# Column order of the broadcast destination-score row that feeds the per-row softmax maximum

A Trainium2 kernel in raw Bass, reviewed for correctness before it was run.

## The reference

~~~python
import numpy as np
import jax
import jax.numpy as jnp
def _softmax(x, axis=-1):
    return jax.nn.softmax(x, axis=axis)
def _gelu(x):
    return jax.nn.gelu(x, approximate=True)
def _silu(x):
    return jax.nn.silu(x)
def _sigmoid(x):
    return jax.nn.sigmoid(x)
def _layernorm(x, axis=-1, eps=1e-05):
    m = jnp.mean(x, axis=axis, keepdims=True)
    v = jnp.var(x, axis=axis, keepdims=True)
    return (x - m) / jnp.sqrt(v + eps)
def _scatter_add(tgt, idx, src, axis=0):
    return tgt.at[idx].add(src)
def _segment_sum(src, seg, n):
    return jax.ops.segment_sum(src, seg, n)
kernel_name = 'mk_adj_resnorm_d4_adj_r2_c228e2'
def setup_inputs(seed: int=0):
    np.random.seed(seed)
    _w = jnp.asarray
    def _rec_inputs():
        import jax
        import jax.numpy as jnp
        _gk = jax.random.key(seed)
        x = -9.806e-05 + 1 * jax.random.normal(jax.random.fold_in(_gk, 1), (4096, 64), jnp.float32)
        _a = jax.random.bernoulli(jax.random.fold_in(_gk, 2), 0.000976562, (4096, 4096))
        _a = jnp.logical_or(_a, jnp.swapaxes(_a, -1, -2))
        _a = jnp.logical_or(_a, jnp.eye(4096, dtype=bool))
        adj = _a.astype(jnp.int32)
        return (x, adj)
    x, adj = _rec_inputs()
    def _L0_gnn_setup():
        import jax, jax.numpy as jnp
        import numpy as np
        ALPHA = 0.2
        NEG_BIG = -9000000000000000.0
        key = jax.random.key(seed)
        k1, k2, k3, k4, k5 = jax.random.split(key, 5)
        N, M, F_in, F_out = (4096, 4096, 64, 64)
        item_embs = jax.random.normal(k1, (N, F_in), dtype=jnp.float32)
        entity_embs = jax.random.normal(k2, (M, F_in), dtype=jnp.float32)
        adj = jax.random.randint(k3, (N, M), 0, 2, dtype=jnp.int32)
        W = jax.random.normal(k4, (F_in, F_out), dtype=jnp.float32)
        a = jax.random.normal(k5, (2 * F_out, 1), dtype=jnp.float32)
        return {'item_embs': item_embs, 'entity_embs': entity_embs, 'adj': adj, 'W': W, 'a': a}
    _L0_gnn_all = _L0_gnn_setup()
    _L0_gnn_in = {k: v for k, v in _L0_gnn_all.items() if k in ('entity_embs', 'W', 'a')}
    del _L0_gnn_all
    def _L1_gnn_setup():
        import jax, jax.numpy as jnp
        import numpy as np
        ALPHA = 0.2
        NEG_INF = -9000000000000000.0
        key = jax.random.key(seed)
        k1, k2, k3, k4 = jax.random.split(key, 4)
        N, F_IN, F_OUT = (512, 64, 64)
        h = jax.random.normal(k1, (N, F_IN), dtype=jnp.float32)
        adj = jax.random.randint(k2, (N, N), 0, 2, dtype=jnp.int32)
        lim_W = 1.414 * np.sqrt(6.0 / (F_IN + F_OUT))
        W = jax.random.uniform(k3, (F_IN, F_OUT), minval=-lim_W, maxval=lim_W, dtype=jnp.float32)
        lim_a = 1.414 * np.sqrt(6.0 / (2 * F_OUT + 1))
        a = jax.random.uniform(k4, (2 * F_OUT, 1), minval=-lim_a, maxval=lim_a, dtype=jnp.float32)
        return {'h': h, 'adj': adj, 'W': W, 'a': a}
    _L1_gnn_all = _L1_gnn_setup()
    _L1_gnn_in = {k: v for k, v in _L1_gnn_all.items() if k in ('W', 'a')}
    del _L1_gnn_all
    def _L2_gnn_setup():
        import jax, jax.numpy as jnp
        import numpy as np
        N = 4096
        D = 64
        NEG_INF = -9000000000000000.0
        LEAKY_SLOPE = 0.01
        key = jax.random.key(seed)
        k1, k2, k3 = jax.random.split(key, 3)
        h = jax.random.normal(k1, (N, D), dtype=jnp.float32)
        adj = jax.random.randint(k2, (N, N), 0, 2, dtype=jnp.int32)
        bound = float(np.sqrt(6.0 / (2 * D + 1)))
        a = jax.random.uniform(k3, (2 * D, 1), dtype=jnp.float32, minval=-bound, maxval=bound)
        return {'h': h, 'adj': adj, 'a': a}
    _L2_gnn_all = _L2_gnn_setup()
    _L2_gnn_in = {k: v for k, v in _L2_gnn_all.items() if k in ('a',)}
    del _L2_gnn_all
    def _L3_gnn_setup():
        import jax, jax.numpy as jnp
        import numpy as np
        ALPHA = 0.2
        MASK_VAL = -9000000000000000.0
        key = jax.random.key(seed)
        k1, k2, k3 = jax.random.split(key, 3)
        N, D = (4096, 64)
        h = jax.random.normal(k1, (N, D), dtype=jnp.float32)
        adj = jax.random.randint(k2, (N, N), 0, 2, dtype=jnp.int32)
        a = jax.random.normal(k3, (2 * D, 1), dtype=jnp.float32) * (1.414 / np.sqrt(D))
        return {'h': h, 'adj': adj, 'a': a}
    _L3_gnn_all = _L3_gnn_setup()
    _L3_gnn_in = {k: v for k, v in _L3_gnn_all.items() if k in ('a',)}
    del _L3_gnn_all
    return {'x': x, 'adj': adj, 'L0_gnn_entity_embs': _L0_gnn_in['entity_embs'], 'L0_gnn_W': _L0_gnn_in['W'], 'L0_gnn_a': _L0_gnn_in['a'], 'L1_gnn_W': _L1_gnn_in['W'], 'L1_gnn_a': _L1_gnn_in['a'], 'L2_gnn_a': _L2_gnn_in['a'], 'L3_gnn_a': _L3_gnn_in['a']}
def reference(x, adj, L0_gnn_entity_embs, L0_gnn_W, L0_gnn_a, L1_gnn_W, L1_gnn_a, L2_gnn_a, L3_gnn_a):
    import jax
    import jax.numpy as jnp
    def _L0_gnn_ref(item_embs, entity_embs, adj, W, a):
        import jax, jax.numpy as jnp
        import numpy as np
        ALPHA = 0.2
        NEG_BIG = -9000000000000000.0
        F_out = W.shape[1]
        Wh = item_embs @ W
        We = entity_embs @ W
        a1 = a[:F_out, 0]
        a2 = a[F_out:, 0]
        scores = (Wh @ a1)[:, None] + (We @ a2)[None, :]
        e = jnp.where(scores > 0, scores, ALPHA * scores)
        e = jnp.where(adj > 0, e, NEG_BIG)
        attention = jax.nn.softmax(e, axis=1)
        entity_emb_weighted = attention @ entity_embs
        h_prime = entity_emb_weighted + item_embs
        return jax.nn.elu(h_prime)
    def _L1_gnn_ref(h, adj, W, a):
        import jax, jax.numpy as jnp
        import numpy as np
        ALPHA = 0.2
        NEG_INF = -9000000000000000.0
        F_OUT = W.shape[1]
        Wh = h @ W
        a1, a2 = (a[:F_OUT, 0], a[F_OUT:, 0])
        e = (Wh @ a1)[:, None] + (Wh @ a2)[None, :]
        e = jax.nn.leaky_relu(e, negative_slope=ALPHA)
        scores = jnp.where(adj > 0, e, jnp.float32(NEG_INF))
        attention = jax.nn.softmax(scores, axis=1)
        h_prime = attention @ Wh
        return jax.nn.elu(h_prime)
    def _L2_gnn_ref(h, adj, a):
        import jax, jax.numpy as jnp
        import numpy as np
        N = 4096
        D = 64
        NEG_INF = -9000000000000000.0
        LEAKY_SLOPE = 0.01
        a1 = a[:D, 0]
        a2 = a[D:, 0]
        src = h @ a1
        dst = h @ a2
        e = src[:, None] + dst[None, :]
        e = jnp.where(e > 0, e, LEAKY_SLOPE * e)
        e = jnp.where(adj > 0, e, NEG_INF)
        attention = jax.nn.softmax(e, axis=1)
        h_prime = attention @ h
        return h_prime
    def _L3_gnn_ref(h, adj, a):
        import jax, jax.numpy as jnp
        import numpy as np
        ALPHA = 0.2
        MASK_VAL = -9000000000000000.0
        D = h.shape[1]
        wh1 = h @ a[:D, :]
        wh2 = h @ a[D:, :]
        e = wh1 + wh2.T
        e = jnp.where(e > 0, e, ALPHA * e)
        scores = jnp.where(adj > 0, e, MASK_VAL)
        attention = jax.nn.softmax(scores, axis=1)
        h_prime = attention @ h
        return jax.nn.relu(h_prime)
    x = _layernorm(x + _L0_gnn_ref(x, L0_gnn_entity_embs, adj, L0_gnn_W, L0_gnn_a), axis=-1)
    x = _layernorm(x + _L1_gnn_ref(x, adj, L1_gnn_W, L1_gnn_a), axis=-1)
    x = _layernorm(x + _L2_gnn_ref(x, adj, L2_gnn_a), axis=-1)
    x = _layernorm(x + _L3_gnn_ref(x, adj, L3_gnn_a), axis=-1)
    return x
_drawn_inputs = setup_inputs
def setup_inputs(seed=0):
    import zlib
    import numpy as np
    out = dict(_drawn_inputs(seed))
    spreads = {}
    factors = {}
    for name, (base, spread) in spreads.items():
        noise = np.random.default_rng([zlib.crc32(name.encode()), seed]).standard_normal(out[name].shape)
        drawn = base * np.exp(spread * noise) if base else spread * noise
        out[name] = jnp.asarray(drawn.astype(out[name].dtype))
    for name, factor in factors.items():
        out[name] = (out[name] * factor).astype(out[name].dtype)
    return out
~~~

## The kernel before

This version produced NaN or inf:

~~~text
NonfiniteError: dt.float32@U_set:[[2048, 128], [1, 512]]_acted has 1 nonfinite elements, 0.00152587890625%
~~~

~~~python
from contextlib import ExitStack
import concourse.bass as bass
from concourse import mybir
ALU = mybir.AluOpType
ACT = mybir.ActivationFunctionType
AX = mybir.AxisListType
F32 = mybir.dt.float32
BF16 = mybir.dt.bfloat16
U8 = mybir.dt.uint8
I32 = mybir.dt.int32
RMAX = bass.bass_isa.ReduceOp.max
P = 128
SLOPE = (0.2, 0.2, 0.01, 0.2)
ELU, NONE, RELU = "elu", "none", "relu"
OUTPUT = (ELU, ELU, NONE, RELU)
EPS = 1e-5
TINY = 1e-38
MAGIC = float(0x5F3759DF)
def build(nc, x, adj, ent, W0, a0, W1, a1, a2, a3, out):
    N, F = x.shape
    NB = N // P
    SB = 4
    NS = NB // SB
    CW = SB * P
    F1 = F + 1
    RING = 4
    CHUNK = 1024
    NCH = N // CHUNK
    LAYERS = 4
    ctx = ExitStack()
    with ctx:
        def sb(name, shape, dt):
            return ctx.enter_context(nc.sbuf_tensor(name, shape, dt))
        def ps(name):
            return ctx.enter_context(nc.psum_tensor(name, [P, 512], F32))
        def sem(name):
            return ctx.enter_context(nc.semaphore(name))
        h = [sb("h0", [P, NB, F1], F32), sb("h1", [P, NB, F1], F32)]
        agg = sb("agg", [P, NB, F1], F32)
        tmp = sb("tmp", [P, NB, F1], F32)
        identf = sb("identf", [P, P], F32)
        identb = sb("identb", [P, P], BF16)
        onesf = sb("onesf", [P, P], F32)
        picks = sb("picks", [65, P], BF16)
        wmat = sb("wmat", [F, 2, F], F32)
        acol = sb("acol", [F, LAYERS, 2], F32)
        arep = sb("arep", [F, P], F32)
        wt = sb("wt", [F, 2, F], F32)
        wrow = sb("wrow", [P, LAYERS, 2, F], F32)
        E = sb("E", [F1, 2, F1], F32)
        colsum = sb("colsum", [F1, P], F32)
        meanrow = sb("meanrow", [P, F1], F32)
        scol = sb("scol", [P, NB], F32)
        dcol = sb("dcol", [P, NB], F32)
        ycol = sb("ycol", [P, NB], F32)
        st = sb("st", [P, 8, NB], F32)
        ext = sb("ext", [P, 4], F32)
        exta = sb("exta", [P, 4], F32)
        drow = sb("drow", [P, N], F32)
        nat = sb("nat", [P, 2, SB, N], BF16)
        junk = sb("junk", [P, CHUNK], BF16)
        rmax = sb("rmax", [P, SB, NCH], F32)
        sm = sb("sm", [P, 8, SB], F32)
        diag = sb("diag", [P, 2, SB, P], F32)
        xrow = sb("xrow", [P, CW], F32)
        s2hi = sb("s2hi", [65, CW], BF16)
        s2r = sb("s2r", [65, CW], F32)
        s2mid = sb("s2mid", [65, CW], BF16)
        s2rows = sb("s2rows", [65, CW], BF16)
        U = sb("U", [P, RING, CW], F32)
        stg = sb("stg", [P, 2, NB, CW], U8)
        numT = sb("numT", [F1, CW], F32)
        Wp = [ps(f"Wp{i}") for i in range(RING)]
        acc = ps("acc")
        rowp = [ps("rowp0"), ps("rowp1")]
        natp = ps("natp")
        maskT = nc.dram_tensor("maskT", [NB, P, N], U8, kind="Internal").ap()
        loaded = sem("loaded")
        consts = sem("consts")
        setup_pe = sem("setup_pe")
        setup_dve = sem("setup_dve")
        setup_act = sem("setup_act")
        hready = sem("hready")
        stored = sem("stored")
        out_ready = sem("out_ready")
        adj_v = adj.rearrange("(p b) j -> b p j", b=NB)
        nat_j = nat[:, :, :, :].rearrange("p h k (j b) -> p h k b j", b=NB)
        x_v = x.rearrange("(p b) f -> p b f", b=NB)
        ent_v = ent.rearrange("(p b) f -> p b f", b=NB)
        out_v = out.rearrange("(p b) f -> p b f", b=NB)
        mask_v = maskT.rearrange("b p i -> p b i")
        L = []
        for l in range(LAYERS):
            L.append({n: sem(f"{n}_{l}") for n in (
                "ext_ready", "ext_all", "diag_d", "drow_mm", "drow_ok", "cs_mm", "cs_ok", "mr_mm", "mr_ok",
                "landed0", "landed1", "landed2", "landed3", "landed4", "landed5", "landed6", "landed7",
                "binned", "diag_ok", "rows_mm", "rows_ev", "res_ok", "rows_ok", "turned", "saved",
                "w_full", "u_full", "p_full", "acc_full", "numt_ok", "nat_mm", "agg_ok",
                "elu_in", "elu_out", "layer")})
        block = ctx.enter_context(nc.Block())
        def src(l):
            return 1 if l == 0 else (l + 1) % 2
        def res(l):
            return 0 if l == 0 else (l + 1) % 2
        def dst(l):
            return 0 if l == 0 else l % 2
        @block.sync
        def _(sp):
            sp.dma_start(h[0][:, :, 0:F], x_v).then_inc(loaded, 16)
            sp.dma_start(h[1][:, :, 0:F], ent_v).then_inc(loaded, 16)
            sp.dma_start(wmat[:, 0, :], W0).then_inc(loaded, 16)
            sp.dma_start(wmat[:, 1, :], W1).then_inc(loaded, 16)
            for l, a in enumerate((a0, a1, a2, a3)):
                for t in range(2):
                    sp.dma_start(acol[:, l, t:t + 1], a[F * t:F * t + F, :]).then_inc(loaded, 16)
            for l in range(LAYERS):
                S = L[l]
                with sp.Fori(0, N - 2 * CW + 1, 2 * CW) as i0:
                    for half in range(2):
                        sp.wait_ge(S["saved"], i0 + (half + 1) * CW)
                        sp.dma_start(mask_v[:, :, bass.ds(i0 + half * CW, CW)], stg[:, half]).then_inc(stored, 16)
            sp.wait_ge(L[LAYERS - 1]["layer"], 1)
            sp.dma_start(out_v, h[dst(LAYERS - 1)][:, :, 0:F]).then_inc(out_ready, 16)
            sp.wait_ge(out_ready, 16)
            sp.wait_ge(stored, 16 * NS * LAYERS)
        @block.gpsimd
        def _(pool):
            nc.gpsimd.memset(identf[:], 0.0).then_inc(consts, 1)
            pool.wait_ge(consts, 1)
            nc.gpsimd.affine_select(out=identf[:], in_=identf[:], compare_op=ALU.not_equal, fill=1.0, base=0,
                                    pattern=[[-1, P]], channel_multiplier=1).then_inc(consts, 1)
            for l in range(LAYERS):
                S = L[l]
                def load(s, half):
                    for k in range(SB):
                        pool.dma_start(nat[:, half, k, :], adj_v[s * SB + k]).then_inc(
                            S[f"landed{half * SB + k}"], 16)
                if l:
                    pool.wait_ge(L[l - 1]["layer"], 1)
                load(0, 0)
                pool.wait_ge(S["ext_ready"], 1)
                nc.gpsimd.partition_all_reduce(exta[:, 0:2], ext[:, 0:2], P, RMAX).then_inc(S["ext_all"], 1)
                with pool.Fori(0, NS // 2) as J:
                    pool.wait_ge(S["turned"], J * 2 * NB)
                    load(J * 2 + 1, 1)
                    pool.wait_ge(S["turned"], J * 2 * NB + NB)
                    load((J * 2 + 2) % NS, 0)
        @block.tensor
        def _(pe):
            pe.wait_ge(setup_dve, 1)
            for m in range(2):
                nc.tensor.matmul(rowp[0][0:F, F * m:F * m + F], wmat[:, m, :], identf[0:F, 0:F],
                                 start=True, stop=True).then_inc(setup_pe, 1)
            for l in range(LAYERS):
                for t in range(2):
                    n = 2 * l + t
                    pe.wait_ge(setup_dve, 2 + n)
                    rhs = wt[:, l, :] if l < 2 else identf[0:F, 0:F]
                    nc.tensor.matmul(rowp[1][:, 0:F], arep[:, :], rhs, start=True, stop=True).then_inc(setup_pe, 1)
            for l in range(LAYERS):
                S = L[l]
                V = h[src(l)]
                e = E[:, 1 if l == 1 else 0, :]
                pe.wait_ge(hready, l + 1)
                for b in range(NB):
                    mm = nc.tensor.matmul(natp[0:F1, 0:P], V[:, b, :], onesf[:, :], start=(b == 0), stop=(b == NB - 1))
                mm.then_inc(S["cs_mm"], 1)
                pe.wait_ge(S["cs_ok"], 1)
                nc.tensor.matmul(natp[:, 0:F1], colsum[:, :], e, start=True, stop=True).then_inc(S["mr_mm"], 1)
                for c in range(N // CW):
                    pe.wait_ge(S["diag_d"], c + 1)
                    if c >= 2:
                        pe.wait_ge(S["drow_ok"], c - 1)
                    nc.tensor.matmul(rowp[c % 2][:, :], onesf[:, :], diag[:, c % 2], start=True, stop=True).then_inc(
                        S["drow_mm"], 1)
                with pe.Fori(0, NS // 2) as J:
                    for half in range(2):
                        s = J * 2 + half
                        pe.wait_ge(S["diag_ok"], s + 1)
                        for q in range(2):
                            mm = nc.tensor.matmul(rowp[q][:, :], onesf[:, :], diag[:, q], start=True, stop=True)
                        mm.then_inc(S["rows_mm"], 1)
                        pe.wait_ge(S["binned"], s * SB + SB)
                        for t in range(NB + 3):
                            if t < NB:
                                for k in range(SB):
                                    mm = nc.tensor.matmul(Wp[t % RING][:, P * k:P * k + P], nat_j[:, half, k, t, :],
                                                          identb[:, :], start=(k == 0), stop=True,
                                                          skip_group_check=True)
                                mm.then_inc(S["turned"], 1)
                            if 0 <= t - 1 < NB:
                                if t == 1:
                                    pe.wait_ge(S["rows_ok"], s + 1)
                                pe.wait_ge(S["saved"], (s * NB + t) * (CW // NB))
                                nc.tensor.matmul(Wp[(t - 1) % RING][:, :], picks[:, :], s2rows[:, :], start=False,
                                                 stop=True, skip_group_check=True).then_inc(S["w_full"], 1)
                            if 0 <= t - 3 < NB:
                                b = t - 3
                                pe.wait_ge(S["p_full"], s * NB + b + 1)
                                mm = nc.tensor.matmul(acc[0:F1, :], V[:, b, :], U[:, b % RING, :], start=(b == 0),
                                                      stop=(b == NB - 1))
                        mm.then_inc(S["acc_full"], 1)
                        pe.wait_ge(S["numt_ok"], s + 1)
                        for k in range(SB):
                            mm = nc.tensor.matmul(natp[:, F1 * k:F1 * k + F1], numT[:, P * k:P * k + P], e,
                                                  start=True, stop=True)
                        mm.then_inc(S["nat_mm"], 1)
        @block.scalar
        def _(act):
            for l in range(LAYERS):
                S = L[l]
                act.wait_ge(S["cs_mm"], 1)
                nc.scalar.activation(colsum[:, :], natp[0:F1, 0:P], ACT.Copy).then_inc(S["cs_ok"], 1)
                act.wait_ge(S["mr_mm"], 1)
                nc.scalar.activation(meanrow[:, :], natp[:, 0:F1], ACT.Copy).then_inc(S["mr_ok"], 1)
                for c in range(N // CW):
                    act.wait_ge(S["drow_mm"], c + 1)
                    nc.scalar.activation(drow[:, CW * c:CW * c + CW], rowp[c % 2][:, :], ACT.Copy).then_inc(
                        S["drow_ok"], 1)
                with act.Fori(0, NS // 2) as J:
                    for half in range(2):
                        s = J * 2 + half
                        act.wait_ge(stored, 16 * NS * l + 32 * J)
                        act.wait_ge(S["rows_mm"], s + 1)
                        nc.scalar.activation(s2hi[:, :], rowp[0][0:65, :], ACT.Copy).then_inc(S["rows_ev"], 1)
                        nc.scalar.activation(s2rows[0:1, :], rowp[0][0:1, :], ACT.Copy).then_inc(S["rows_ev"], 1)
                        nc.scalar.activation(xrow[:, :], rowp[1][:, :], ACT.Copy).then_inc(S["rows_ev"], 1)
                        for t in range(NB + 2):
                            if t < NB:
                                act.wait_ge(S["turned"], s * NB + t + 1)
                                nc.scalar.activation(stg[:, half, t, :], Wp[t % RING][:, :], ACT.Relu,
                                                     bias=1.0).then_inc(S["saved"], CW // NB)
                            if t >= 2:
                                b = t - 2
                                act.wait_ge(S["u_full"], s * NB + b + 1)
                                nc.scalar.activation(U[:, b % RING, :], U[:, b % RING, :], ACT.Exp,
                                                     bias=dcol[:, b:b + 1]).then_inc(S["p_full"], 1)
                        act.wait_ge(S["acc_full"], s + 1)
                        nc.scalar.activation(numT[:, :], acc[0:F1, :], ACT.Copy).then_inc(S["numt_ok"], 1)
                        act.wait_ge(S["nat_mm"], s + 1)
                        nc.scalar.activation(agg[:, bass.ts(s, SB), :],
                                             natp[:, 0:SB * F1].rearrange("p (k f) -> p k f", k=SB),
                                             ACT.Copy).then_inc(S["agg_ok"], 1)
                if OUTPUT[l] == ELU:
                    act.wait_ge(S["elu_in"], 1)
                    nc.scalar.activation(tmp[:, :, 0:F], tmp[:, :, 0:F], ACT.Exp).then_inc(S["elu_out"], 1)
        @block.vector
        def _(dve):
            v = nc.vector
            def then_drain(_):
                dve.drain()
            def rows_of(col, n):
                return col.unsqueeze(2).to_broadcast([P, n, F])
            def scores(l):
                for t, (node, col) in enumerate(((h[res(l)], scol), (h[src(l)], dcol))):
                    v.tensor_tensor(tmp[:, :, 0:F], node[:, :, 0:F],
                                    wrow[:, l, t, :].unsqueeze(1).to_broadcast([P, NB, F]), ALU.mult)
                    dve.drain()
                    v.tensor_reduce(col[:, :], tmp[:, :, 0:F], AX.X, ALU.add)
                    dve.drain()
                v.tensor_scalar(ycol[:, :], dcol[:, :], -(1.0 - SLOPE[l]), None, ALU.mult)
                v.tensor_reduce(ext[:, 0:1], dcol[:, :], AX.X, ALU.max)
                v.tensor_reduce(ext[:, 1:2], dcol[:, :], AX.X, ALU.min, negate=True)
                dve.drain().then_inc(L[l]["ext_ready"], 1)
            v.memset(onesf[:], 1.0)
            v.memset(picks[:], 0.0)
            v.memset(s2rows[:], 0.0)
            for b in range(2):
                v.memset(h[b][:, :, F:F1], 1.0)
            dve.drain()
            for r in (0, 32, 64):
                v.memset(picks[r:r + 1, :], 1.0)
            dve.wait_ge(consts, 2)
            v.tensor_copy(identb[:], identf[:])
            dve.wait_ge(loaded, 16 * 12)
            for m in range(2):
                v.tensor_copy(E[:, m, :], identf[0:F1, 0:F1])
            dve.drain()
            v.tensor_copy(E[0:F, 1, 0:F], wmat[:, 1, :])
            dve.drain().then_inc(setup_dve, 1)
            dve.wait_ge(setup_pe, 2)
            v.tensor_copy(wt[:, :, :], rowp[0][0:F, 0:2 * F].rearrange("p (m f) -> p m f", m=2))
            for l in range(LAYERS):
                for t in range(2):
                    n = 2 * l + t
                    v.tensor_scalar(arep[:, :], onesf[0:F, :], acol[:, l, t:t + 1], None, ALU.mult)
                    dve.drain().then_inc(setup_dve, 1)
                    dve.wait_ge(setup_pe, 3 + n)
                    v.tensor_copy(wrow[:, l, t, :], rowp[1][:, 0:F])
                    dve.drain()
            scores(0)
            dve.drain().then_inc(hready, 1)
            for l in range(LAYERS):
                S = L[l]
                slope = SLOPE[l]
                for c in range(NB // SB):
                    if c >= 2:
                        dve.wait_ge(S["drow_mm"], c - 1)
                    v.tensor_tensor(diag[:, c % 2], identf[:, :].unsqueeze(1).to_broadcast([P, SB, P]),
                                    dcol[:, SB * c:SB * c + SB].unsqueeze(2).to_broadcast([P, SB, P]),
                                    ALU.mult).then_inc(S["diag_d"], 1)
                dve.wait_ge(S["ext_all"], 1)
                v.tensor_tensor(ext[:, 2:3], exta[:, 0:1], exta[:, 1:2], ALU.add)
                dve.drain()
                v.tensor_scalar(ext[:, 3:4], ext[:, 2:3], -2.0, -256.0, ALU.mult, ALU.add)
                v.tensor_scalar(exta[:, 2:3], exta[:, 1:2], -1.0, None, ALU.mult)
                dve.drain()
                dve.wait_ge(S["drow_ok"], N // CW)
                dve.wait_ge(S["drow_mm"], N // CW)
                def binarise(half, k, turn):
                    dve.wait_ge(S[f"landed{half * SB + k}"], turn)
                    v.tensor_scalar(nat[:, half, k, :], nat[:, half, k, :], 0.0, ext[:, 3:4], ALU.is_le, ALU.mult)
                    dve.drain().then_inc(S["binned"], 1)
                def row_max(half, k, c):
                    dve.drain()
                    v.tensor_tensor_reduce(junk[:, :], nat[:, half, k, CHUNK * c:CHUNK * c + CHUNK],
                                           drow[:, CHUNK * c:CHUNK * c + CHUNK], 1.0, -3.0e38, ALU.add, ALU.max,
                                           rmax[:, k, c:c + 1])
                def row_terms(s):
                    dve.drain()
                    v.tensor_reduce(sm[:, 0, :], rmax[:, :, :], AX.X, ALU.max)
                    dve.drain()
                    v.tensor_scalar(sm[:, 1, :], sm[:, 0, :], exta[:, 2:3], None, ALU.max)
                    dve.drain()
                    sc = scol[:, bass.ts(s, SB)]
                    v.tensor_tensor(sm[:, 2, :], sm[:, 1, :], sc, ALU.add)
                    dve.drain()
                    v.scalar_tensor_tensor(out=sm[:, 3, :], in0=sm[:, 2, :], scalar=slope, in1=sm[:, 2, :],
                                           op0=ALU.mult, op1=ALU.max)
                    dve.drain()
                    v.scalar_tensor_tensor(out=sm[:, 4, :], in0=sc, scalar=slope, in1=sm[:, 3, :],
                                           op0=ALU.mult, op1=ALU.subtract)
                    v.tensor_scalar(sm[:, 5, :], sc, 1.0 - slope, None, ALU.mult)
                    dve.drain()
                    v.tensor_tensor(diag[:, :, :, :].rearrange("p q k j -> p (q k) j"),
                                    identf[:, :].unsqueeze(1).to_broadcast([P, 2 * SB, P]),
                                    sm[:, 4:6, :].rearrange("p q k -> p (q k)").unsqueeze(2).to_broadcast(
                                        [P, 2 * SB, P]), ALU.mult).then_inc(S["diag_ok"], 1)
                for k in range(SB):
                    binarise(0, k, 16)
                    for c in range(NCH):
                        row_max(0, k, c)
                row_terms(0)
                with dve.Fori(0, NS // 2) as J:
                    for half in range(2):
                        s = J * 2 + half
                        dve.wait_ge(S["rows_ev"], 3 * s + 3)
                        v.tensor_tensor(s2r[:, :], rowp[0][0:65, :], s2hi[:, :], ALU.subtract)
                        dve.drain()
                        v.tensor_copy(s2mid[:, :], s2r[:, :])
                        dve.drain()
                        v.tensor_copy(s2rows[32:33, :], s2mid[32:33, :])
                        v.tensor_tensor(s2rows[64:65, :], s2r[64:65, :], s2mid[64:65, :], ALU.subtract)
                        dve.drain().then_inc(S["rows_ok"], 1)
                        for t in range(NB):
                            dve.wait_ge(S["w_full"], s * NB + t + 1)
                            v.scalar_tensor_tensor(out=U[:, t % RING, :], in0=xrow[:, :], scalar=ycol[:, t:t + 1],
                                                   in1=Wp[t % RING][:, :], op0=ALU.max,
                                                   op1=ALU.add).then_inc(S["u_full"], 1)
                            if t % 8 == 0:
                                binarise(1 - half, t // 8, 16 * J + (16 if half == 0 else 32))
                            if t % 2 == 1:
                                row_max(1 - half, t // 8, t % 8 // 2)
                        row_terms((s + 1) % NS)
                dve.wait_ge(S["agg_ok"], NS)
                dve.wait_ge(S["mr_ok"], 1)
                den = agg[:, :, F:F1].rearrange("p b o -> p (b o)")
                v.tensor_scalar(st[:, 0, :], den, 0.0, None, ALU.is_le)
                dve.drain()
                v.tensor_tensor(tmp[:, :, :], st[:, 0, :].unsqueeze(2).to_broadcast([P, NB, F1]),
                                meanrow[:, :].unsqueeze(1).to_broadcast([P, NB, F1]), ALU.mult)
                dve.drain()
                v.tensor_tensor(agg[:, :, :], agg[:, :, :], tmp[:, :, :], ALU.add)
                dve.drain()
                v.reciprocal(st[:, 1, :], den)
                dve.drain()
                A = agg[:, :, 0:F]
                Z = tmp[:, :, 0:F]
                H = h[res(l)][:, :, 0:F]
                v.tensor_tensor(A, A, rows_of(st[:, 1, :], NB), ALU.mult)
                dve.drain()
                if l == 0:
                    v.tensor_tensor(A, A, H, ALU.add)
                    dve.drain()
                if OUTPUT[l] == ELU:
                    v.tensor_scalar(Z, A, 0.0, None, ALU.min)
                    dve.drain().then_inc(S["elu_in"], 1)
                    dve.wait_ge(S["elu_out"], 1)
                    v.scalar_tensor_tensor(out=A, in0=A, scalar=0.0, in1=Z, op0=ALU.max, op1=ALU.add)
                    dve.drain()
                    v.scalar_tensor_tensor(out=A, in0=A, scalar=-1.0, in1=H, op0=ALU.add, op1=ALU.add)
                elif OUTPUT[l] == RELU:
                    v.scalar_tensor_tensor(out=A, in0=A, scalar=0.0, in1=H, op0=ALU.max, op1=ALU.add)
                else:
                    v.tensor_tensor(A, A, H, ALU.add)
                dve.drain()
                v.tensor_reduce(st[:, 2, :], A, AX.X, ALU.add)
                dve.drain()
                v.tensor_scalar(st[:, 3, :], st[:, 2, :], 1.0 / F, None, ALU.mult)
                dve.drain()
                v.tensor_tensor(A, A, rows_of(st[:, 3, :], NB), ALU.subtract)
                dve.drain()
                v.tensor_tensor(Z, A, A, ALU.mult)
                dve.drain()
                v.tensor_reduce(st[:, 4, :], Z, AX.X, ALU.add)
                dve.drain()
                v.tensor_scalar(st[:, 5, :], st[:, 4, :], 1.0 / F, EPS, ALU.mult, ALU.add)
                dve.drain()
                v.tensor_scalar(st[:, 6, :].bitcast(I32), st[:, 5, :].bitcast(I32), 1, None,
                                ALU.logical_shift_right)
                dve.drain()
                v.tensor_scalar(st[:, 7, :].bitcast(I32), st[:, 6, :].bitcast(I32), -1.0, MAGIC, ALU.mult, ALU.add)
                dve.drain()
                for _ in range(4):
                    v.tensor_tensor(st[:, 6, :], st[:, 7, :], st[:, 7, :], ALU.mult)
                    dve.drain()
                    v.scalar_tensor_tensor(out=st[:, 6, :], in0=st[:, 6, :], scalar=-0.5, in1=st[:, 5, :],
                                           op0=ALU.mult, op1=ALU.mult)
                    dve.drain()
                    v.scalar_tensor_tensor(out=st[:, 7, :], in0=st[:, 6, :], scalar=1.5, in1=st[:, 7, :],
                                           op0=ALU.add, op1=ALU.mult)
                    dve.drain()
                v.tensor_tensor(h[dst(l)][:, :, 0:F], A, rows_of(st[:, 7, :], NB), ALU.mult)
                dve.drain().then_inc(S["layer"], 1)
                if l + 1 < LAYERS:
                    scores(l + 1)
                    dve.drain().then_inc(hready, 1)
_INS = ["x", "adj", "L0_gnn_entity_embs", "L0_gnn_W", "L0_gnn_a", "L1_gnn_W", "L1_gnn_a", "L2_gnn_a", "L3_gnn_a"]
def kernel(**inputs):
    import numpy as _np
    import concourse.bacc as _bacc
    from concourse import mybir as _mybir
    from concourse.bass_utils import run_bass_kernel_spmd as _run
    nc = _bacc.Bacc("TRN2", target_bir_lowering=False, num_devices=1)
    arrays, args = {}, []
    for name in _INS:
        a = _np.ascontiguousarray(inputs[name])
        arrays[f"in_{name}_dram"] = a
        args.append(nc.dram_tensor(f"in_{name}_dram", a.shape, _mybir.dt.from_np(a.dtype), kind="ExternalInput").ap())
    shape = inputs["x"].shape
    res = nc.dram_tensor("out_dram", shape, _mybir.dt.float32, kind="ExternalOutput").ap()
    build(nc, *args, res)
    r = _run(nc, [arrays], core_ids=[0])
    return r.results[0]["out_dram"]
~~~

## The change

The kernel runs four graph-attention layers with residual and layernorm. Each row's softmax shift comes from a masked maximum of the destination scores in `drow` over the adjacency row in `nat`. The change stores `drow` through a view, `drow_b`, so that column `j*32+b` holds the score of node `j*32+b`, the order in which the adjacency columns arrive from DRAM. With both operands of `row_max` in one order, the shift is the true row maximum and the exponent stays at or below zero.

~~~diff
--- before.py
+++ after.py
@@ -84,8 +84,9 @@
         stored = sem("stored")
         out_ready = sem("out_ready")
         adj_v = adj.rearrange("(p b) j -> b p j", b=NB)
         nat_j = nat[:, :, :, :].rearrange("p h k (j b) -> p h k b j", b=NB)
+        drow_b = drow[:, :].rearrange("p (j b) -> p b j", b=NB)
         x_v = x.rearrange("(p b) f -> p b f", b=NB)
         ent_v = ent.rearrange("(p b) f -> p b f", b=NB)
         out_v = out.rearrange("(p b) f -> p b f", b=NB)
         mask_v = maskT.rearrange("b p i -> p b i")
@@ -214,9 +215,10 @@
                 act.wait_ge(S["mr_mm"], 1)
                 nc.scalar.activation(meanrow[:, :], natp[:, 0:F1], ACT.Copy).then_inc(S["mr_ok"], 1)
                 for c in range(N // CW):
                     act.wait_ge(S["drow_mm"], c + 1)
-                    nc.scalar.activation(drow[:, CW * c:CW * c + CW], rowp[c % 2][:, :], ACT.Copy).then_inc(
+                    nc.scalar.activation(drow_b[:, SB * c:SB * c + SB, :],
+                                         rowp[c % 2][:, :].rearrange("p (b j) -> p b j", b=SB), ACT.Copy).then_inc(
                         S["drow_ok"], 1)
                 with act.Fori(0, NS // 2) as J:
                     for half in range(2):
                         s = J * 2 + half
~~~

## The check

The check is the build for the chip, then a run in the instruction-level simulator with its race detector on. The run must end, and the outputs must be finite and agree with the reference within bounds. The ways it can end:

A. it passes
B. a data race: two accesses to the same memory (SBUF, PSUM or DRAM) that nothing orders, a PSUM bank conflict among them
C. a semaphore race: a wait that different increments can meet, or an increment or clear that is not ordered with a wait and can change what the wait sees
D. deadlock or hang: instructions wait on each other for ever, whether the build finds the cycle, the simulator stops, or the run times out
E. NaN or inf turns up in an output or on the way
F. wrong values: finite, but they differ from the reference by more than the check allows
G. a read of memory that was never written or still holds another tile's data, or an access out of bounds
H. the build refuses the kernel: no space, an operand or instruction that the hardware rules do not allow, or a check of the builder such as low-precision accumulation
I. the chip stops the program with an error

## The review, before the run

**Layout of the changed write.** Nodes map as `(p b)`, so `dcol[j, b]` is node `32j+b`. Chunk c builds `diag[p,k,j] = ident[p,j]*dcol[p,4c+k]`. The ones matmul therefore gives `rowp[c%2][:, 128k+j] = d[32j+4c+k]`.

The old store put that at `drow[512c+128k+j]`, while `nat` keeps natural columns (`nat_j` splits `"(j b)"`). The new store writes `drow_b[:, 4c+k, j]`, which is column `32j+4c+k`. Eight chunks of 4x128 cover all 4096 columns once, so nothing stays unwritten. Both sides of the activation are [128,4,128].

**Does this explain the inf?** In layer 0, d has a standard deviation near 64 and a row has about 9 neighbours. A maximum over the wrong nodes can fall more than 88 short in a few percent of rows. Spread over 32 blocks, that gives about one overflow per 128x512 block, which matches "1 nonfinite elements".

With the right maximum m, `sm[:,3]` is leaky(s+m). U+d equals slope·s + d + max((1-slope)s, -(1-slope)d) - M, which is e-M and at most rounding error. Non-edges sit at or below about -256 because `ext[:,3]` is -2·range-256, so they underflow to 0. `adj` contains the identity, so den is about 1 or more and the reciprocal is safe.

**Order on `drow`.** ACT writes it after `drow_mm`. DVE reads it after `dve.wait_ge(S["drow_ok"], N // CW)`, which covers all eight writes, so interleaving the chunks adds no hazard. The next layer's writes wait on `drow_mm`, then `diag_d`, which follows DVE's last `row_max`. The ACT writes interleave but are disjoint. The code already has that pattern in the `h` loads beside the memset of column F.

**PSUM.**
- `Wp` ring: transpose T reuses block T-4. PE waited `p_full` for T-4 at step T-1, which follows DVE's read.
- The `picks` matmul waits `saved` at 16 per block, so ACT has left the bank. Only k=0 has start set; k=1..3 overwrite cleared bits and `picks` adds, as the Trainium skill's "PSUM — Partial Sum Buffer" page describes.
- `rowp`: DVE reads after `rows_ev` 3s+3, and PE rewrites after the next `diag_ok`.
- `acc` and `natp`: guarded by `numt_ok` and by ACT's program order.

**SBUF reuse.**
- `U[t%4]`: DVE writes after `w_full` t, issued at PE step t+1. The matmul reading block t-4 ran at step t-1, and matmuls complete in order per the skill's "TensorE: Matmul & The Clock Gate" page.
- `xrow` and `s2rows`: ACT waits `rows_mm`, which needs DVE's next `row_terms`.
- `nat`: loads wait `turned` at 64J and 64J+32, after both readers.
- `stg`: `stored` must reach 128l+32J, which covers both prior stores.

**Counts.** `landed0..3` end at 16+4·16=80, and the last wait is 16·3+32=80. `landed4..7` end at 64 and the last wait is 64. `binned` is 4(s+1) when PE needs it. `saved` ends at 4096, which is SP's last wait. `loaded` is 12·16. The ninth `diag_ok` goes unused. PE step T needs only ACT and DVE work for blocks T-1 and T-3 and, at step 1, `rows_ok`, so there is no cycle.

**Numerics.** The three-way bf16 split keeps about 24 bits of the row term. `junk` is bf16, but even a rounded maximum would only move a shift that cancels in the division. The magic-number guess is coarse in fp32, and four Newton steps repair it. ELU, residual, slopes, W1 through `E`, and the ping-pong `src`, `res`, `dst` all match the reference.

**Least trusted.** The old run very likely stopped within the first blocks of layer 0. The end-of-step path (`numT`, `natp`, `agg`), the int32 rsqrt seed and the later layers therefore rest on reading alone. No fault was found there.

A 76%, B 5%, C 2%, D 3%, E 4%, F 7%, G 1%, H 1%, I 1%.

Forecast: A.

## The result

The version passed the check.

## Why

The two runs decide this case. The two versions differ only in the column order of `drow`. The earlier run stopped on one nonfinite element of `U` after an activation; this one finishes and matches the reference.

**Column order.** `dcol[j, b]` holds the score of node 32j+b. For chunk c, `diag` and the ones matmul leave the score of node 32j+4c+k at column 128k+j of `rowp[c % 2]`. The new store sends it through `drow_b[:, SB * c:SB * c + SB, :]`, which is column 32j+4c+k. `nat` keeps its columns in DRAM order, so `row_max` now adds the mask of a node to the score of the same node.

The old store used column 512c+128k+j. Only columns 0 and 4095 kept their node, so a row's shift then came almost wholly from unrelated nodes. In layer 0 the scores spread by about 64, so a shift more than about 88.7 too low, which overflows Exp in fp32, is within reach. The reported share, 0.00152587890625%, is exactly one of 128·512 elements, the size of one `U` slot.

A shift far too high could have been quieter. A whole row could underflow, and `v.tensor_scalar(st[:, 0, :], den, 0.0, None, ALU.is_le)` would treat it as a row without edges. That was not run on its own.

**The slip that would pass a shape check.** Rearranging `rowp` as `p (j b) -> p b j` would give the same [128, 4, 128] shape and a wrong order again. Not run.

**Order on `drow`.** One chunk now touches columns across all of `drow`, while the first `row_max` reads columns 0 to 1023. This is safe because DVE waits for all eight stores with `dve.wait_ge(S["drow_ok"], N // CW)`. A gate on the first two chunks would have been enough for that first `row_max` in the old layout and would race in the new one; not run. The next layer's stores wait for `drow_mm`, which follows `diag_d`, which DVE issues after its last `row_max` and several drains.

**Exponent after the change.** `sm[:, 3]` is the leaky value of s plus the true masked maximum. For an edge, U plus its bias is e minus that maximum, so at most rounding error. Non-edges carry about -2·range-256 and underflow to zero. The identity in `adj` gives every row an edge, so `den` stays positive.

**Rings.** Transpose T enters a `Wp` bank after PE has waited `p_full` for block T-4, one step earlier. That follows both the ACT read into `stg` and the DVE read. The slot `U[:, t % RING, :]` is rewritten after `w_full` of block t, which PE issues behind the matmul that read block t-4.

**Prefetch count.** The last load refills half 0 with step 0. It is awaited: `landed0` to `landed3` reach 16·5 = 80, and the last wait is 16·3+32 = 80. No load is left in flight when the next layer starts.

**Not settled.** The message names neither layer nor step for the old overflow. Which rows had wrong shifts, and how many, is not shown. The pass covers the later layers and the layernorm as a whole, without isolating any of them.

## On a chip

The pass leaves open whether the chip keeps every same-engine dependency on the Vector engine. The Trainium skill's "VectorE: DVE Perf Modes" page reports stale reads when one Vector operation feeds the next with no semaphore between them, and this code orders those chains by explicit `dve.drain()` calls. No chip run is shown, so neither this nor the speed of the strided store is confirmed.

## The review in hindsight

The forecast was right. The deciding step was following one score through the layouts, from node 32j+4c+k in `dcol` through `rowp` to its old and new column in `drow`. It then set the result against the order that `nat_j` implies for `nat`. Linking this to the earlier message through the spread of the layer 0 scores and the 128x512 count made the change a credible explanation of the old failure.

The review also checked that interleaved chunks stay covered by the wait for all eight `drow_ok` increments, which was the main new ordering question.

Two statements were firmer than their support. "A few percent of rows" was given without a calculation. "The old run very likely stopped within the first blocks of layer 0" is an inference, since the message names no layer. The review also did not mention that the old order could produce shifts that were too high, which could have ended in the empty-row branch with finite wrong values. None of this affects the verdict on the new version.

## What to carry to other kernels

When two operands meet element by element, follow one index through every rearrange on both sides, because a permuted view can have the same shape, and then a shape check does not refuse it. A softmax shift taken over the wrong elements may not cancel harmlessly once the scores spread beyond the range of Exp; here it turned up as a single nonfinite element. When a store changes from contiguous to interleaved chunks, check that the reader waits for all chunks and not only for those that used to cover its range.
